# A change to a kernel

A Trainium2 kernel in raw Bass. Each change is traced through the code before it is run; then its result is given, and at the end why.

## The inputs

From the reference program:

~~~python
kernel_name = 'mk_gnn_resnorm_d4_gnn_r8_887f20'
~~~

The reference program's inputs, by name, type and shape:

~~~text
x: float32 [1250, 1024]
src: int32 [21250]
dst: int32 [21250]
L0_gnn_qmask: float32 [50, 60, 2]
L0_gnn_W1: float32 [1024, 512]
L0_gnn_b1: float32 [512]
L0_gnn_gate_w: float32 [4, 1024, 1]
L0_gnn_gate_b: float32 [4, 1]
L1_gnn_W_self0: float32 [1024, 1024]
L1_gnn_W_neigh0: float32 [1024, 1024]
L1_gnn_b0: float32 [1024]
L1_gnn_W_self1: float32 [1024, 1024]
L1_gnn_W_neigh1: float32 [1024, 1024]
L1_gnn_b1: float32 [1024]
L2_gnn_W: float32 [1024, 1024]
L2_gnn_a: float32 [1, 2048]
L3_gnn_W: float32 [1024, 1024]
L3_gnn_b: float32 [1024]
~~~

## The kernel

This version passes the check below. Parts that the changes do not touch are left out, as marked.

~~~python
import numpy as np
import concourse.bass as bass
from concourse import mybir
from contextlib import ExitStack
from dataclasses import dataclass
from itertools import accumulate
N, D, E = 1250, 1024, 21250
T = 125
NT = N // T
# ... lines 10 to 28 stand in the diff
X0_AT = [2 * k for k in range(8)]
X_FROM = 16
X_UNITS = 64
X_AT = [X_FROM + u * (NC - X_FROM) // X_UNITS for u in range(X_UNITS)]
X_END = [X_AT[8 * n + 7] for n in range(8)]
@dataclass
class Job:
    kind: str
    d: int = 0
    half: int = 0
    layer: int = 0
    w: int = -1
    second: bool = False
class Waiter:
    def __init__(self, eng):
        self.eng, self.seen = eng, {}
    def wait_ge(self, sem, v):
        if v > self.seen.get(id(sem), 0):
            self.eng.wait_ge(sem, v)
            self.seen[id(sem)] = v
def schedule():
    jobs = [Job("x1", n, w=0) for n in range(NT)]
    for k in range(4):
# ... lines 52 to 71 left out
def numbered(*kinds):
    at = [j for j, job in enumerate(JOBS) if job.kind in kinds]
    return at, {j: i for i, j in enumerate(at)}
# ... lines 75 to 80 left out
for _j, _job in enumerate(JOBS):
    if _job.w >= 0:
        LAST_X[_job.w] = _j
FIRST_X = {h: next(j for j, job in enumerate(JOBS) if job.w == h) for h in LAST_X}
# ... lines 85 to 97 left out
FI = {j: i for i, j in enumerate(FJ)}
PJ = [j for j, job in enumerate(JOBS) if job.kind in ("gate", "att", "kept", "loop") or job.second]
PI = {j: i for i, j in enumerate(PJ)}
J0 = {k: next(j for j, job in enumerate(JOBS) if job.kind == "gate" and job.layer == k) for k in range(4)}
# ... lines 102 to 133 left out
for _j, _job in enumerate(JOBS):
# ... lines 135 to 140 left out
ATT = [_j for _j, _job in enumerate(JOBS) if _job.kind == "att"]
# ... lines 142 to 157 left out
for _h in range(1, NH):
# ... lines 159 to 162 left out
    elif FIRST_X[_h] - _f <= 5:
# ... lines 164 to 166 left out
        if _slabs[_ring:]:
            SLAB_AT.setdefault(_f + 1, []).extend(_slabs[_ring:])
            LAST_SLABS.add(_f + 1)
# ... lines 170 to 174 left out
def banks():
    idle, had, held, bank, before = list(range(6)), [None] * 6, {}, {}, {}
    for j, job in enumerate(JOBS):
# ... lines 178 to 197 left out
for _j, _job in enumerate(JOBS):
    if _job.second:
        PARTNER[_j] = next(i for i, o in enumerate(JOBS) if o.kind in ("mean", "self") and o.kind != _job.kind
                           and (o.d, o.half, o.layer) == (_job.d, _job.half, _job.layer))
W2_AT = {}
for _j, _job in enumerate(JOBS):
    if _job.layer == 1 and _job.half == 0 and (_job.kind == "self" or (_job.kind == "z" and _job.d > 3)):
        W2_AT[_j] = len(W2_AT)
def r_uses():
    of, by, n = {}, {}, 0
    for j, job in enumerate(JOBS):
# ... lines 209 to 220 left out
def tail_groups():
    of, all_ = {}, [6 + i % 2 for i in range(3 * NT + 1)]
    amid = {}
    for j, job in enumerate(JOBS):
# ... lines 225 to 236 left out
        elif f in (0, 1, 2):
            what = ["x", "x"]
        else:
            what = []
        of[j] = []
        g = 0
        for w in what:
            b = 6 + job.d % 2 if w in ("row", "rows", "wc") else 6 + g % 2
            g += w not in ("row", "rows", "wc")
            of[j].append((len(all_), w, b))
            all_.append(b)
    return of, all_, amid
GROUPS, GROUP_BANK, AMID = tail_groups()
def tail_turn(j):
    return j + 3 + (finishes(j) == 1 and JOBS[j].d >= NT - 2)
TAIL_AT = {}
for _j in range(NT - 3, NJ):
    TAIL_AT.setdefault(tail_turn(_j), []).append(_j)
AMID_AT = {tail_turn(j) + 1: j for j in AMID}
TAIL_FIRST = {j for j in FJ if finishes(j) == 1 or finishes(j) == 0 and j + 3 < LAST_GATE}
def same_bank_before(i):
    return next((k for k in range(i - 1, -1, -1) if GROUP_BANK[k] == GROUP_BANK[i]), None)
# ... lines 259 to 265 stand in the diff
    AXX = mybir.AxisListType.X
    FMAX = 3.0e38
    def dram(name, shape, dt):
        return nc.dram_tensor(name, shape, dt, kind="Internal").ap()
    a_d = dram("a_d", (NT, 128, NT * T), i16)
    at_d = dram("at_d", (NT, 128, NT * T), i16)
    x_d = [dram(f"x_d{i}", (NT, 128, D), f32) for i in range(3)]
    xT_d = [xT] + [dram(f"xT_d{i}", (NT, 128, 8 * T), f32) for i in range(1, 4)]
    hT_d = dram("hT_d", (NT, 128, 8 * T), f32)
    yl_d = dram("yl_d", (NT, 128, HW), f32)
    ul_d = dram("ul_d", (NT, 128, HW), f32)
    m_d = dram("m_d", (NT, 128, NT * T), f32)
    WHALF = [W1]
    for wn, wsf in ((Wn0, Ws0), (Wn1, Ws1)):
        for f in range(2):
            WHALF += [wn[:, f * HW:(f + 1) * HW], wsf[:, f * HW:(f + 1) * HW]]
    for w in (W2, W3):
        WHALF += [w[:, f * HW:(f + 1) * HW] for f in range(2)]
    COLS3 = ((0, 4), (4, 8), (8, 10))
    ctx = ExitStack()
    with ctx:
        def sb(name, shape, dt, c=None):
            return (c or ctx).enter_context(nc.sbuf_tensor(name, shape, dt))
        def sem(name):
            return ctx.enter_context(nc.semaphore(name))
        te, ve, ac, po, sy = nc.tensor, nc.vector, nc.scalar, nc.gpsimd, nc.sync
# ... lines 292 to 300 left out
        half = sb("half", [128, 2 * NT], f32)
# ... lines 302 to 306 left out
        sm = sb("sm", [128, 16], f32)
        flags = sb("flags", [1, 2], i32)
        WC = sb("WC", [128, 2, 8], f32)
        WP = sb("WP", [128, 2, 2, 8], f32)
        GB = sb("GB", [128, 4], f32)
        PQ = [[sb(f"P{i}", [T, NT], f32), sb(f"Q{i}", [T, NT], f32)] for i in range(2)]
        RS = sb("RS", [T, NT], f32)
        st = sb("st", [T, NT, 12], f32)
        st4 = sb("st4", [T, 4, 6], f32)
        mv = sb("mv", [T, NT, 6], f32)
        bank = [ctx.enter_context(nc.psum_tensor(f"bank{i}", [128, HW], f32)) for i in range(8)]
        Zh = sb("Zh", [T, NT, HW], fr)
        Zl = sb("Zl", [T, NT, HW], fr)
        GF = sb("G", [128, NT, HW], f32)
        G = GF[0:T, :, :]
        GW = sb("GW", [128, 2, D], f32)
        B = sb("B", [128, HW], f32)
        GSF = sb("GSF", [128, D], bf)
        GS, GS2 = GSF[0:T, :], GSF[:, 0:HW]
        Mh = [sb("Mh0", [T, NT, T], fr)]
        Ml = [sb("Ml0", [T, NT, T], fr)]
        TF = [sb(f"Tt{i}", [128, NT * T], f32) for i in range(2)]
        Tt = [t[0:T, :].rearrange("p (a c) -> p a c", c=T) for t in TF]
        ArF = [sb(f"Ar{i}", [128, NT, T], i16) for i in range(2)]
        Ar = [t[0:T, :, :] for t in ArF]
# ... lines 332 to 341 stand in the diff
        oL = [sb(f"oL{i}", [T, BATCH, T + 1], bf, ca) for i in range(2)]
        zz = sb("zz", [128, HW], bf, ca)
        Af = [sb(f"Af{i}", [T, NT, T], f32, ca) for i in range(2)]
        AF16 = [sb(f"A16{i}", [128, NT, T], i16, ca) for i in range(2)]
        AT16 = [sb(f"AT16{i}", [128, NT, T], i16, ca) for i in range(2)]
        A16 = [t[0:T, :, :] for t in AF16]
        ca.close()
        Mh += [sb(f"Mh{i}", [T, NT, T], fr) for i in (1, 2)]
        Ml += [sb(f"Ml{i}", [T, NT, T], fr) for i in (1, 2)]
        RF = [sb(f"R{i}", [128, HW], f32) for i in range(4)]
        UF = [sb(f"U{i}", [128, HW], f32) for i in range(2)]
        R, U = [r[0:T, :] for r in RF], [u[0:T, :] for u in UF]
        XB = sb("XO", [128, 2 * D], f32)
        XF = [XB[:, i * D:(i + 1) * D] for i in range(2)]
        XO = [t[0:T, :] for t in XF]
        T3 = [TF[0][:], TF[1][:], XB[:, 0:NT * T]]
        Tt.append(XB[0:T, 0:NT * T].rearrange("p (a c) -> p a c", c=T))
        XT = [sb(f"XT{i}", [128, 8, T], f32) for i in range(2)]
        ZA = [(Zh[:, n, :], Zl[:, n, :]) for n in range(NT)]
        ZB = [(wh[n][0:T, :], wl[n][0:T, :]) for n in range(NSLOT)] + [(t[0:T, 0:HW], t[0:T, HW:2 * HW]) for t in XL]
        STG = [ws[0][:], ws[1][:]] + [TF[i // 2][:, (i % 2) * HW:(i % 2) * HW + HW] for i in range(4)] + [u[:] for u in UF] + \
            [GW[:, 1, f * HW:(f + 1) * HW] for f in range(2)] + [XB[:, f * HW:(f + 1) * HW] for f in range(2)]
        d_edge, d_gb, d_b = sem("d_edge"), sem("d_gb"), sem("d_b")
        d_stage = [sem(f"d_stage{i}") for i in range(12)]
        d_xs = [sem(f"d_xs{i}") for i in range(2)]
        d_ar = [sem(f"d_ar{i}") for i in range(2)]
        d_t = [sem(f"d_t{i}") for i in range(2)]
        d_m = [sem(f"d_m{i}") for i in range(3)]
        d_r = [sem(f"d_r{i}") for i in range(4)]
        d_gw = [sem(f"d_gw{i}") for i in range(2)]
        d_yl = [sem(f"d_yl{i}") for i in range(2)]
        d_ul = [sem(f"d_ul{i}") for i in range(2)]
        d_a = [sem(f"d_a{i}") for i in range(2)]
        d_at = [sem(f"d_at{i}") for i in range(2)]
        d_xt = [sem(f"d_xt{i}") for i in range(2)]
        d_xo = [sem(f"d_xo{i}") for i in range(2)]
        d_ol = [sem(f"d_ol{i}") for i in range(2)]
        d_or = [sem(f"d_or{i}") for i in range(2)]
        s_pad, s_p, s_zz = sem("s_pad"), sem("s_p"), sem("s_zz")
        s_pool0, s_flag, s_a16, s_ok, s_ol, s_ch, s_ev = (sem(n) for n in (
            "s_pool0", "s_flag", "s_a16", "s_ok", "s_ol", "s_ch", "s_ev"))
        s_deg, s_rstd = sem("s_deg"), sem("s_rstd")
        s_xh, s_xl, s_wh, s_wl = (sem(n) for n in ("s_xh", "s_xl", "s_wh", "s_wl"))
        s_tanh, s_sum, s_leak, s_exp, s_mul = (sem(n) for n in ("s_tanh", "s_sum", "s_leak", "s_exp", "s_mul"))
        s_mh, s_ml, s_half, s_diag = (sem(n) for n in ("s_mh", "s_ml", "s_half", "s_diag"))
        s_mm, s_ms, s_tt, s_te = (sem(n) for n in ("s_mm", "s_ms", "s_tt", "s_te"))
        s_zh, s_zl, s_g, s_post, s_pq = (sem(n) for n in ("s_zh", "s_zl", "s_g", "s_post", "s_pq"))
# ... lines 389 to 394 stand in the diff
        gS, gP = sem("gS"), sem("gP")
        own = {"v": 0, "a": 0, "p": 0}
        def chain(e, ins):
            own[e] += 1
            ins.then_inc(s_own[e], 1)
        def t_release(q, j):
            if j is None:
                return
            q.wait_ge(s_ml, m_done(j))
            if JOBS[j].kind == "att":
                q.wait_ge(s_half, JOBS[j].d + 1)
                m_stored(q, j)
        def m_stored(q, j):
            d = JOBS[j].d
            q.wait_ge(d_m[d % 3], 16 * (d // 3 + 1))
        def r_release(q, i):
            if i < 0:
                return
            j = R_BY[i]
            if j in W2_AT:
                q.wait_ge(s_w2, W2_AT[j] + 1)
            elif JOBS[j].kind == "gate" and JOBS[j].layer < 3:
# ... lines 417 to 426 left out
        def build_over(q):
            q.wait_ge(s_ch, NC)
# ... lines 429 to 477 left out
        def h_of(f, d):
            return next(j for j, job in enumerate(JOBS) if job.layer == 1 and job.second and (job.half, job.d) == (f, d))
# ... lines 480 to 489 left out
        def sync_program(_):
            q = Waiter(sy)
            def stage(g):
                h, k = divmod(g, 8)
                stage_free(q, g)
                sy.dma_start(STG[staging(g)], WHALF[h][k * 128:(k + 1) * 128, :]).then_inc(d_stage[staging(g)], 16)
            def load_bias(src, last):
                if last is not None:
                    q.wait_ge(s_post, PI[last] + 1)
                sy.dma_start(B[:], src.rearrange("(o c) -> o c", o=1).partition_broadcast(128)
                             .rearrange("p o c -> p (o c)")).then_inc(d_b, 16)
            def load_gate(k):
# ... lines 502 to 508 left out
                sy.dma_start(GW[:, k % 2, :], gw[k].rearrange("c o -> o c").partition_broadcast(128)
                             .rearrange("p o c -> p (o c)")).then_inc(d_gw[k % 2], 16)
            def load_r(i, src):
                r_release(q, i - 4)
                sy.dma_start(RF[i % 4][:], src).then_inc(d_r[i % 4], 16)
            def load(j):
                job = JOBS[j]
                if job.kind in ("x1", "z", "self"):
# ... lines 517 to 527 left out
                    sy.dma_start(xs[i % 2][:], src.rearrange("p (k n) -> p k n", k=8)).then_inc(d_xs[i % 2], 16)
                    return
                if job.kind == "mean" and job.d == 0:
                    f, l = job.half, job.layer - 1
                    prev = next((o for o in range(j - 1, -1, -1) if JOBS[o].second), None)
                    load_bias((b0, bb1)[l][f * HW:(f + 1) * HW], prev)
                if job.kind == "loop" and job.d == 0:
                    prev = next(o for o in range(j - 1, -1, -1) if o in PI)
                    load_bias(b3[job.half * HW:(job.half + 1) * HW], prev)
                if job.kind == "gate" and job.d == 5 and job.layer < 2:
                    load_gate(job.layer + 2)
                if job.kind == "kept":
                    t_release(q, T_BEFORE[j])
                    m_stored(q, ATT[job.d])
                    sy.dma_start(TF[t_slot(j)][:], m_d[job.d]).then_inc(d_t[t_slot(j)], 16)
# ... lines 543 to 558 left out
                sy.dma_start(ArF[i % 2][:], src).then_inc(d_ar[i % 2], 16)
            def store_left(d):
                q.wait_ge(s_pu, d + 1)
                q.wait_ge(d_ul[d % 2], 16 * (d // 2))
                sy.dma_start(ul_d[d], UF[d % 2][:]).then_inc(d_ul[d % 2], 16)
            def late(j):
                job = JOBS[j]
                if j == LAST_GATE + 2:
                    q.wait_ge(s_post, PI[J0[3]])
                    for i in range(2):
                        sy.dma_start(GW[:, i, :], a2[0:1, i * D:(i + 1) * D].partition_broadcast(128)
                                     .rearrange("p o c -> p (o c)")).then_inc(d_gw[i], 16)
                if j in W2_AT:
# ... lines 572 to 574 left out
                    sy.dma_start(RF[i % 4][:], W2[k * 128:(k + 1) * 128, h * HW:(h + 1) * HW]).then_inc(d_r[i % 4], 16)
                    return
                if j + 2 < NJ and JOBS[j + 2].kind == "att":
                    o = j + 2
                    q.wait_ge(s_mul, mul_done(o))
                    sy.dma_start(m_d[JOBS[o].d], T3[t_slot(o)]).then_inc(d_m[JOBS[o].d % 3], 16)
# ... lines 581 to 593 left out
                    load_r(R_OF[j][0], ul_d[d])
                elif R_OF[j]:
                    L = {2: 0, 3: 1, 4: 2}[job.layer]
                    x_stored(q, fin_of(L, d))
                    load_r(R_OF[j][0], x_d[L][d][:, f * HW:(f + 1) * HW])
            def result(j):
                if finishes(j) != 3:
                    return
                d, r = JOBS[j].d, R[R_OF[j][0] % 4]
                q.wait_ge(s_xr, d + 1)
                o = out[d * T:(d + 1) * T, HW:D]
                sy.dma_start(o[0:120, :], r[0:120, :]).then_inc(d_or[0], 16)
                sy.dma_start(o[120:T, :], r[120:T, :]).then_inc(d_or[1], 16)
            def store_x1(d):
                q.wait_ge(s_g, d + 1)
                q.wait_ge(d_yl[d % 2], 16 * (d // 2))
                sy.dma_start(yl_d[d], GF[:, d, :]).then_inc(d_yl[d % 2], 16)
            def store_counts(b):
                q.wait_ge(s_a16, b + 1)
                q.wait_ge(d_a[b % 2], 16 * (b // 2))
                sy.dma_start(a_d[b].rearrange("p (a c) -> p a c", c=T), AF16[b % 2][:]).then_inc(d_a[b % 2], 16)
                q.wait_ge(s_te, at_group(b, 2) + 1)
# ... lines 616 to 622 stand in the diff
            load(1)
            sy.dma_start(GB[:], gb.rearrange("k o -> o k").partition_broadcast(128).rearrange("p o k -> p (o k)")) \
                .then_inc(d_gb, 16)
            load_bias(b1, None)
            load_gate(0)
            load_gate(1)
            for b in range(NT):
                if b + 2 < NT:
                    load(b + 2)
                store_counts(b)
                if b == NT - 3:
                    load(J0[0])
                    load(J0[0] + 1)
            for d in range(NT - 1):
                store_x1(d)
            for j in range(NT - 1, NJ + 3):
                if j == J0[3]:
                    build_over(q)
                if j < NJ:
                    late(j)
                if j == J0[0]:
                    store_x1(NT - 1)
# ... lines 645 to 654 left out
        def tensor_program(_):
# ... lines 656 to 683 left out
            def attention_row(j):
# ... lines 685 to 691 left out
                te.transpose(bank[b][0:T, 0:T], PQ[0][1][:, d:d + 1].to_broadcast([T, T]), ident[0:T, 0:T]) \
# ... lines 693 to 703 left out
            def rows(i, b, which):
                q.wait_ge(s_q, which.stop)
                for n, d in enumerate(which):
                    m = te.transpose(bank[b][0:T, n * T:(n + 1) * T], PQ[0][0][:, d:d + 1].to_broadcast([T, T]),
# ... lines 708 to 713 left out
            def zeroed(b, stop):
                w = NT * (BLOCK[b][1] - BLOCK[b][0])
# ... lines 716 to 718 left out
            def chunk(c):
                lo_, hi_ = WIN[c]
                q.wait_ge(s_ol, c // BATCH + 1)
                q.wait_ge(s_ok, c + 1)
                for b in SPAN[c]:
                    if c == C_FIRST[b] and b >= 4:
                        q.wait_ge(s_ev, b - 3)
                    u, w = max(lo_, BLOCK[b][0]), min(hi_ + 1, BLOCK[b][1])
                    m = te.matmul(bank[b % 4][0:T, NT * (u - BLOCK[b][0]):NT * (w - BLOCK[b][0])],
                                  oL[c // BATCH % 2][:, c % BATCH, 0:T], oK[c % RING][:, NT * (u - lo_):NT * (w - lo_)],
                                  start=(c == C_FIRST[b]), stop=(c == C_LAST[b]), skip_group_check=True)
                m.then_inc(s_ch, 1)
            def build():
                q.wait_ge(s_pool0, 3)
                q.wait_ge(s_zz, 1)
                q.wait_ge(s_flag, 1)
                te.matmul(bank[7][0:1, 0:1], sm[0:T, 1:2], ones[0:T, 0:1], start=True, stop=True).then_inc(s_row, 1)
                q.wait_ge(s_flag, 2)
# ... lines 737 to 739 left out
                with nc.body("pe_chunks", valid_engines=[te.engine]):
                    for c in range(NC):
                        if c == NC - HINT:
# ... lines 743 to 757 left out
                with nc.body("pe_general", valid_engines=[te.engine]):
                    te.sem_inc(gP, 1)
                    for t in range(NT):
                        for b in range(3 * t, 3 * t + 3):
                            zeroed(b, False)
                            w = NT * (BLOCK[b][1] - BLOCK[b][0])
                            with te.Fori(0, NC) as c:
                                te.wait_ge(gS, 2)
                                te.sem_clear(gS)
                                te.matmul(bank[b % 4][0:T, 0:w], oL[0][:, 0, 0:T], oK[0][:, 0:w], start=False,
# ... lines 768 to 785 left out
            def m_product(j):
# ... lines 787 to 792 left out
                for n, s in enumerate(order):
# ... lines 794 to 815 left out
            def last_product():
# ... lines 817 to 824 left out
                for n, (u, w) in enumerate(PARTS):
# ... lines 826 to 845 left out
            def tail(j):
# ... lines 847 to 849 left out
                for i, what, b in GROUPS[j]:
# ... lines 851 to 859 left out
                    if what == "row":
                        q.wait_ge(s_post, PI[j] + 1)
                        col = PQ[(job.layer + 1) % 2][0]
                        te.transpose(bank[b][0:T, 0:T], col[:, job.d:job.d + 1].to_broadcast([T, T]), ident[0:T, 0:T]) \
                            .then_inc(s_tt, 1)
                        continue
                    if what == "wc":
                        q.wait_ge(s_wc, 1)
                        a, g = divmod(job.d, 2)
                        for k in range(4):
                            m = te.transpose(bank[b][:, k * 128:(k + 1) * 128],
                                             WC[:, a, 4 * g + k:4 * g + k + 1].to_broadcast([128, 128]), ident[:, :])
# ... lines 872 to 885 left out
            for j in range(NT - 1, NJ + 3):
# ... lines 887 to 900 left out
                if j == J0[0]:
                    q.wait_ge(s_flag, 3)
                    q.wait_ge(s_g, NT)
                    te.matmul(bank[5][0:1, 0:1], sm[0:T, 3:4], ones[0:T, 0:1], start=True, stop=True).then_inc(s_row, 1)
                if j == J0[0] + 4:
                    q.wait_ge(s_flag, 4)
                    big["v"] = te.value_load(flags[0:1, 1:2], min_val=0, max_val=T)
        def scalar_program(_):
# ... lines 909 to 948 left out
            def tanh(j, blocks):
# ... lines 950 to 953 left out
                q.wait_ge(s_pad, 6)
# ... lines 955 to 978 left out
            def exps(j):
                q.wait_ge(s_leak, JOBS[j].d + 1)
                ac.activation(Tt[t_slot(j)], Tt[t_slot(j)], ACT.Exp, scale=-1.0).then_inc(s_exp, 1)
            def z_upper(i, n, src, scale):
                if scale is None:
                    ac.copy(z_tile(i)[0], src).then_inc(s_zh, 1)
                else:
                    ac.activation(z_tile(i)[0], src, ACT.Copy, scale=scale[:, n:n + 1]).then_inc(s_zh, 1)
            def post(j):
# ... lines 988 to 1001 left out
                elif job.kind in ("att", "kept"):
# ... lines 1003 to 1006 left out
                    ac.activation(U[0], p, ACT.Relu, scale=RS[:, d:d + 1]).then_inc(s_elu, 1)
                    ac.activation(U[1], p, ACT.Exp, scale=RS[:, d:d + 1]).then_inc(s_elu, 1)
            def apply(j):
# ... lines 1010 to 1019 left out
                q.wait_ge(s_pad, 8)
# ... lines 1021 to 1031 left out
                chain("a", ac.activation(X[:, 0:HW], left, ACT.Identity, bias=m[:, 5:6], scale=m[:, 3:4]))
                ac.activation(X[:, HW:D], right, ACT.Identity, bias=m[:, 5:6], scale=m[:, 3:4]).then_inc(s_xo, 1)
# ... lines 1034 to 1036 left out
            def result(j):
# ... lines 1038 to 1041 left out
                ac.activation(G[:, d, :], G[:, d, :], ACT.Identity, bias=mv[:, d, 5:6], scale=mv[:, d, 3:4]) \
# ... lines 1043 to 1094 left out
            def counts(t):
                for n, (u, w) in enumerate(CUTS):
# ... lines 1097 to 1105 left out
            def counts_whole(t):
# ... lines 1107 to 1109 left out
                q.wait_ge(s_pad, 2)
                ac.copy(A16[t % 2], Af[t % 2][:]).then_inc(s_a16, 1)
            def counts_turned(t):
                for n, (u, w) in enumerate(COLS3):
# ... lines 1114 to 1117 left out
                    q.wait_ge(s_pad, 4)
                    ac.activation(AT16[t % 2][0:T, u:w, :], bank[6 + i % 2][0:T, 0:(w - u) * T]
                                  .rearrange("p (a c) -> p a c", c=T), ACT.Copy, accum_out=DEG3[:, t, n:n + 1]).then_inc(s_te, 1)
            ac.dma_start(ei[:, 1, :], ed).then_inc(d_edge, 16)
# ... lines 1122 to 1128 left out
            for t in range(NT):
# ... lines 1130 to 1135 left out
                if t == 1:
                    q.wait_ge(s_pad, 4)
                    slab_split(q, 5)
                    for i in range(2):
                        ac.copy(TF[i][96:128, :], zz[96:128, 0:1].to_broadcast([32, NT * T])).then_inc(s_pad, 1)
# ... lines 1141 to 1197 left out
        def vector_program(_):
            q = Waiter(ve)
            big = {}
            def mine():
                q.wait_ge(s_own["v"], own["v"])
            def slab(g):
                q.wait_ge(s_wh, g + 1)
                ve.tensor_tensor(wl[g % NSLOT][:], STG[staging(g)], wh[g % NSLOT][:].bitcast(f32), ALU.subtract) \
                    .then_inc(s_wl, 1)
            def second(j):
                job = JOBS[j]
                if job.kind in ("x1", "z", "self"):
# ... lines 1210 to 1215 left out
                    ve.tensor_tensor(xl[i % 2][:], xs[i % 2][:], xh[i % 2][:].bitcast(f32), ALU.subtract).then_inc(s_xl, 1)
# ... lines 1217 to 1219 left out
                if job.kind in ("mean", "loop"):
                    M = Ar[AI[j] % 2]
                    with ve.If(big["v"] > 0):
                        ve.tensor_tensor(Ml[i % 3][:], M[:], Mh[i % 3][:].bitcast(f32), ALU.subtract).then_inc(s_ml, 1)
                    with ve.Else():
                        ve.sem_inc(s_ml, 1)
                else:
                    M = Tt[t_slot(j)]
                    ve.tensor_tensor(Ml[i % 3][:], M[:], Mh[i % 3][:].bitcast(f32), ALU.subtract).then_inc(s_ml, 1)
            def second_part(j, part):
                i, blocks = MI[j], blocks_of(j, part)
                q.wait_ge(s_mh, m_done(j) - (part == EARLY))
                ve.tensor_tensor(Ml[i % 3][:, blocks, :], Tt[t_slot(j)][:, blocks, :],
                                 Mh[i % 3][:, blocks, :].bitcast(f32), ALU.subtract).then_inc(s_ml, 1)
            def times(j, part=None):
# ... lines 1235 to 1237 left out
                if job.kind == "gate":
                    q.wait_ge(s_tanh, e_early(j) if part == EARLY else e_done(j))
                    ve.tensor_tensor(t[:, blocks, :], t[:, blocks, :], Ar[a % 2][:, blocks, :], ALU.mult).then_inc(s_mul, 1)
                else:
                    q.wait_ge(s_exp, job.d + 1)
                    ve.scalar_tensor_tensor(t, t, FMAX, Ar[a % 2][:], ALU.min, ALU.mult).then_inc(s_mul, 1)
            def edge(j):
# ... lines 1245 to 1247 left out
                elif job.kind == "loop":
                    a = AI[j]
                    q.wait_ge(d_ar[a % 2], 16 * (a // 2 + 1))
                    ve.tensor_tensor(Ar[a % 2][:, job.d, :], Ar[a % 2][:, job.d, :], ident[0:T, 0:T], ALU.add) \
                        .then_inc(s_diag, 1)
            def leak(j):
                t = Tt[t_slot(j)]
                q.wait_ge(s_sum, JOBS[j].d + 1)
                ve.scalar_tensor_tensor(t, t, 0.1, t, ALU.mult, ALU.max).then_inc(s_leak, 1)
            def row_scale(j):
                d = JOBS[j].d
                q.wait_ge(s_row, 2 + d + 1)
                chain("v", ve.tensor_scalar(RS[:, d:d + 1], bank[6 + d % 2][0:T, 0:1], 1e-5, None, ALU.add))
# ... lines 1261 to 1268 left out
            def z_lower(i, n, src, scale):
                zh, zl = z_tile(i)
                q.wait_ge(s_zh, i + 1)
                if scale is None:
                    ve.tensor_tensor(zl, src, zh.bitcast(f32), ALU.subtract).then_inc(s_zl, 1)
                else:
                    ve.scalar_tensor_tensor(zl, src, scale[:, n:n + 1], zh.bitcast(f32), ALU.mult,
                                            ALU.subtract).then_inc(s_zl, 1)
            def gates(i, src, slot, last):
# ... lines 1278 to 1281 left out
                ve.tensor_tensor_reduce(out=GS[:, 0:HW], in0=src, in1=GW[0:T, slot, HW:D], scale=1.0, scalar=0.0,
                                        op0=ALU.mult, op1=ALU.add, accum_out=PQ[slot][1][:, n:n + 1]).then_inc(s_q, 1)
                q.wait_ge(s_q, i + 1)
                ins = ve.tensor_tensor_reduce(out=GS[:, 0:HW], in0=src, in1=GW[0:T, slot, 0:HW], scale=1.0, scalar=0.0,
                                              op0=ALU.mult, op1=ALU.add, accum_out=PQ[slot][0][:, n:n + 1])
# ... lines 1287 to 1293 left out
            def stats(j, right):
# ... lines 1295 to 1303 left out
                ve.tensor_scalar(m[:, 2:3], m[:, 1:2], 1e-5, None, ALU.add).then_inc(s_post, 1)
            def apply_right(j):
                d, r = JOBS[j].d, R[R_OF[j][0] % 4]
                q.wait_ge(s_rstd, FI[j] + 1)
                ve.tensor_scalar(r, r, mv[:, d, 3:4], mv[:, d, 5:6], ALU.mult, ALU.add).then_inc(s_xr, 1)
            def last_post():
# ... lines 1310 to 1314 left out
                for n, (a, b) in enumerate(PARTS):
                    p = bank[LAST_BANKS[n]][0:T, :]
                    q.wait_ge(s_part, n + 1)
                    chain("v", ve.scalar_tensor_tensor(u[:, a:b], p[:, a:b], D3[:, d:d + 1], B[0:T, a:b], ALU.mult, ALU.add))
                    mine()
                    chain("v", ve.scalar_tensor_tensor(R[r % 4][:, a:b], u[:, a:b], 0.0, R[r % 4][:, a:b], ALU.max, ALU.add))
# ... lines 1321 to 1327 left out
                ve.tensor_scalar(m[:, 2:3], m[:, 1:2], 1e-5, None, ALU.add).then_inc(s_post, 1)
                chain("v", ve.tensor_scalar(m[:, 4:5], m[:, 1:2], 1e-5, -0.5, ALU.add, ALU.mult))
# ... lines 1330 to 1332 left out
                chain("v", ve.tensor_scalar(m[:, 4:5], m[:, 3:4], m[:, 3:4], m[:, 4:5], ALU.mult, ALU.mult))
                mine()
                chain("v", ve.tensor_scalar(m[:, 3:4], m[:, 4:5], 1.5, m[:, 3:4], ALU.add, ALU.mult))
                mine()
                ve.tensor_scalar(m[:, 5:6], m[:, 0:1], m[:, 3:4], -1.0, ALU.mult, ALU.mult).then_inc(s_rstd, 1)
                apply_right(j)
            def after_apply(j):
# ... lines 1340 to 1347 left out
                chain("v", ve.tensor_tensor_reduce(out=GS[:], in0=XO[i % 2][:], in1=GW[0:T, 0, :], scale=1.0, scalar=0.0,
                                                   op0=ALU.mult, op1=ALU.add, accum_out=PQ[0][1][:, d:d + 1]))
                mine()
                ve.tensor_tensor_reduce(out=GS[:], in0=XO[i % 2][:], in1=GW[0:T, 1, :], scale=1.0, scalar=0.0,
                                        op0=ALU.mult, op1=ALU.add, accum_out=PQ[0][0][:, d:d + 1]).then_inc(s_pq, 1)
            def post(j):
# ... lines 1354 to 1360 left out
                elif job.kind == "gate":
# ... lines 1362 to 1365 left out
                    ve.scalar_tensor_tensor(G[:, d, :], p, DIS[:, d:d + 1], G[:, d, :], ALU.mult, ALU.add).then_inc(s_g, 1)
# ... lines 1367 to 1379 left out
                elif job.kind in ("mean", "self"):
# ... lines 1381 to 1390 left out
                    chain("v", ve.scalar_tensor_tensor(u, pa, DEGI[:, d:d + 1], B[0:T, :], ALU.mult, ALU.add))
                    mine()
                    if job.layer == 1:
                        ve.tensor_tensor(u, u, ps, ALU.add).then_inc(s_post, 1)
                        return
                    chain("v", ve.tensor_tensor(u, u, ps, ALU.add))
# ... lines 1397 to 1399 left out
                    if job.half == 0:
                        ve.tensor_tensor(G[:, d, :], u, R[r % 4], ALU.add).then_inc(s_post, 1)
                    else:
                        chain("v", ve.tensor_tensor(R[r % 4], u, R[r % 4], ALU.add))
                        stats(j, R[r % 4])
                elif job.kind in ("att", "kept"):
# ... lines 1406 to 1409 left out
                    chain("v", ve.scalar_tensor_tensor(U[0], U[1], 1.0, U[0], ALU.min, ALU.add))
# ... lines 1411 to 1414 left out
                    ins = ve.scalar_tensor_tensor(o, U[0], -1.0, R[r % 4], ALU.add, ALU.add)
# ... lines 1416 to 1420 left out
                elif job.kind == "loop":
# ... lines 1422 to 1429 left out
                    chain("v", ve.scalar_tensor_tensor(u, p, D3[:, d:d + 1], B[0:T, :], ALU.mult, ALU.add))
# ... lines 1431 to 1434 left out
                    ins = ve.scalar_tensor_tensor(o, u, 0.0, R[r % 4], ALU.max, ALU.add)
                    if f == 0:
# ... lines 1437 to 1440 left out
                        else:
                            for n, (a, b) in enumerate(PARTS):
# ... lines 1443 to 1446 left out
            def w2_step(j):
# ... lines 1448 to 1452 left out
                for i in range(2):
                    q.wait_ge(d_gw[i], 16 * 3)
                    mine()
                    ins = ve.tensor_tensor_reduce(out=GS2[:], in0=RF[r % 4][:], in1=GW[:, i, h * HW:(h + 1) * HW], scale=1.0, scalar=0.0,
                                                  op0=ALU.mult, op1=ALU.add, accum_out=WP[:, h, i, k:k + 1])
# ... lines 1458 to 1461 left out
                if g == 15:
                    q.wait_ge(s_w2, g + 1)
                    mine()
                    ve.tensor_tensor(WC[:], WP[:, 0, :, :], WP[:, 1, :, :], ALU.add).then_inc(s_wc, 1)
            def x1_post(d):
                q.wait_ge(s_mm, d + 1)
                q.wait_ge(d_b, 16)
                q.wait_ge(d_gw[0], 16)
                q.wait_ge(s_zz, 1 + NT)
                if d:
                    q.wait_ge(s_p, d)
                ve.tensor_tensor(G[:, d, :], bank[BANK[d]][0:T, :], B[0:T, :], ALU.add).then_inc(s_g, 1)
                q.wait_ge(s_g, d + 1)
                gates(d, G[:, d, :], 0, s_p)
            def large():
                mine()
                chain("v", ve.reduce_max(sm[0:T, 2:3], DEG[:], AXX))
                mine()
                ve.tensor_scalar(sm[0:T, 3:4], sm[0:T, 2:3], 4096.0, None, ALU.is_gt).then_inc(s_flag, 1)
            def large_known():
                q.wait_ge(s_row, 2)
                ve.tensor_copy(flags[0:1, 1:2], bank[5][0:1, 0:1]).then_inc(s_flag, 1)
                q.wait_ge(s_flag, 4)
# ... lines 1485 to 1514 stand in the diff
            def low_part(i):
                if i >= 2:
# ... lines 1517 to 1523 stand in the diff
                    q.wait_ge(s_ch, c - RING + 1)
                n = NT * (WIN[c][1] + 1 - WIN[c][0])
                ve.tensor_scalar(oK[c % RING][:, 0:n], iot[:, 0:n], kb[:, c:c + 1], None, ALU.is_equal).then_inc(s_ok, 1)
            def build():
                q.wait_ge(s_flag, 2)
                v = ve.value_load(flags[0:1, 0:1], min_val=0, max_val=T)
                before, mark = dict(q.seen), dict(own)
                with ve.If(v < 1):
                    for c in range(HEAD, NC):
                        if c % BATCH == 0:
                            low_part(c // BATCH)
                        key_part(c)
                        for g in range(8):
                            if c == X_AT[g] - 6:
                                slab(g)
                        for n in range(NT - 1):
                            if c == X_AT[8 * n] - 8 if n < 8 else c == NC - 8:
                                second(n)
                        for n in range(7):
                            if c == X_END[n] + RING:
                                x1_post(n)
                        if c == C_LAST[14] + 12:
                            degrees(0, 5)
                        if c in (150, 155, 160):
                            d = (150, 155, 160).index(c)
                            z_lower(d, d, G[:, d, :], DIS)
                after, q.seen = q.seen, before
                own.update(mark)
# ... lines 1552 to 1557 stand in the diff
                    for t in range(NT):
                        for b in range(3 * t, 3 * t + 3):
                            w = NT * (BLOCK[b][1] - BLOCK[b][0])
# ... lines 1561 to 1569 stand in the diff
                        if t < 7:
                            x1_post(t)
                        if t == 5:
                            degrees(0, 5)
                        if t == 8:
                            for d in range(3):
                                z_lower(d, d, G[:, d, :], DIS)
                q.seen = {k: min(n, after.get(k, 0)) for k, n in q.seen.items()}
                x1_post(7)
                second(NT - 1)
                for d in range(3, 5):
                    z_lower(d, d, G[:, d, :], DIS)
                degrees(5, NT)
                times(J0[0], EARLY)
                x1_post(8)
                second_part(J0[0], EARLY)
                large()
                for d in range(5, NT - 1):
                    z_lower(d, d, G[:, d, :], DIS)
                x1_post(NT - 1)
            def degrees(u, w):
                q.wait_ge(s_te, at_group(w - 1, 2) + 1)
                chain("v", ve.reduce_sum(DEG[:, u:w], DEG3[:, u:w, :], AXX))
                mine()
                chain("v", ve.tensor_scalar(DD[:, 0, u:w], DEG[:, u:w], 1.0, None, ALU.max))
                chain("v", ve.tensor_scalar(DD[:, 1, u:w], DEG[:, u:w], 1.0, None, ALU.add))
# ... lines 1596 to 1655 left out
        def gpsimd_program(_):
            q = Waiter(po)
            def mine():
                q.wait_ge(s_own["p"], own["p"])
            def rsqrt(o, v, tmp, exponent):
                chain("p", po.tensor_tensor(o, v, exponent, ALU.pow))
                mine()
                chain("p", po.tensor_tensor(tmp, o, o, ALU.mult))
                mine()
                chain("p", po.tensor_tensor(tmp, tmp, v, ALU.mult))
                mine()
                chain("p", po.tensor_scalar(tmp, tmp, -0.5, 1.5, ALU.mult, ALU.add))
                mine()
                return po.tensor_tensor(o, o, tmp, ALU.mult)
            def ahead(j):
# ... lines 1671 to 1676 left out
                if job.layer == 1:
# ... lines 1678 to 1680 left out
                    po.tensor_tensor(UF[d % 2][:], RF[r[0] % 4][:], RF[r[1] % 4][:], ALU.add).then_inc(s_pu, 1)
                else:
                    q.wait_ge(s_zl, 3 * NT + d + 1)
                    q.wait_ge(s_post, PI[j] + 1)
                    po.tensor_tensor(G[:, d, :], R[r[0] % 4], G[:, d, :], ALU.add).then_inc(s_pu, 1)
            def second(j):
# ... lines 1687 to 1692 left out
                if d >= 2:
                    q.wait_ge(s_row, 2 + d - 1)
                chain("p", po.tensor_tensor(s, t[:, 0:5, :], t[:, 5:10, :], ALU.add))
                mine()
                chain("p", po.tensor_tensor(s[:, 0:2, :], s[:, 0:2, :], s[:, 2:4, :], ALU.add))
                mine()
                po.tensor_tensor(s[:, 0, :], s[:, 0, :], s[:, 4, :], ALU.add).then_inc(s_half, 1)
            def soon(j):
                if finishes(j) is None:
                    return
                i = FI[j]
                m = mv[:, JOBS[j].d, :]
                if i >= NT:
                    q.wait_ge(s_xo, i - NT + 1)
                q.wait_ge(s_post, PI[j] + 1)
                if j == NJ - 1:
                    po.tensor_tensor(m[:, 3:4], m[:, 2:3], half[0:T, 0:1], ALU.pow).then_inc(s_root, 1)
                    return
                chain("p", rsqrt(m[:, 3:4], m[:, 2:3], m[:, 4:5], half[0:T, 0:1]))
                mine()
                po.tensor_scalar(m[:, 5:6], m[:, 0:1], m[:, 3:4], -1.0, ALU.mult, ALU.mult).then_inc(s_rstd, 1)
            def rsqrt_degrees(u, w, n):
# ... lines 1715 to 1721 stand in the diff
            po.affine_select(out=ident[:], in_=ident[:], compare_op=ALU.not_equal, fill=1.0, base=0,
                             pattern=[[-1, 128]], channel_multiplier=1).then_inc(s_pool0, 1)
# ... lines 1724 to 1732 stand in the diff
                for i in FIRST_AT.get(j, []):
                    second(i)
                if j == J0[0]:
                    build_over(q)
                    q.wait_ge(s_deg, 4)
                    for i, t in enumerate(XF):
                        po.memset(t[96:128, :], 0.0).then_inc(s_pad, 1)
                        q.wait_ge(s_pad, 7 + i)
                if j < NJ:
                    ahead(j)
                    soon(j)
        block = ctx.enter_context(nc.Block())
        block.tensor(tensor_program)
        block.vector(vector_program)
        block.scalar(scalar_program)
        block.gpsimd(gpsimd_program)
        block.sync(sync_program)
_OUTS = [((N, D), "float32")]
def kernel(**inputs):
    import numpy as _np
    import concourse.bacc as _bacc
    from concourse import mybir as _mybir
    from concourse.bass_utils import run_bass_kernel_spmd as _run
# ... lines 1756 to 1769 stand in the diff
        "W2": get["L2_gnn_W"], "a2": get["L2_gnn_a"], "W3": get["L3_gnn_W"], "b3": get["L3_gnn_b"],
    }
    args, named = [], {}
    for name, a in arrays.items():
        a = _np.ascontiguousarray(a)
        named[f"in_{name}"] = a
        args.append(nc.dram_tensor(f"in_{name}", a.shape, _mybir.dt.from_np(a.dtype), kind="ExternalInput").ap())
    o = nc.dram_tensor("out_0", _OUTS[0][0], _mybir.dt.float32, kind="ExternalOutput").ap()
    gnn_program(nc, *args, o)
    r = _run(nc, [named], core_ids=[0])
    return r.results[0]["out_0"]
~~~

## The check

Each version is built for the chip and then run in the instruction-level simulator with its race detector on. The run must end, and the outputs must be finite and agree with the reference within bounds. A version can fail by a data race, a semaphore race, a deadlock, NaN or inf, wrong values, a read of memory that it has not written, or a refusal by the build. The simulator fills memory that was never written with NaN and refuses most reads of bytes that still belong to an earlier tile. The race detector takes semaphore waits and drains, with what follows from them, as order. Queue order serves between TensorE's matmuls and transposes, except in the row-tile case below; on another engine it does not order a compute instruction's write after an earlier compute instruction's read, whatever the distance. It also counts as data races, when nothing orders them, two engines on one PSUM bank and 32-partition quadrant, reads included; two matmuls from different row tiles of one tiling mode into one bank and quadrant; and two Pool instructions in which different Q7 cores both read or both write the same 16 partitions, the cores being counted from each operand's start partition. A wait on an engine's compute instruction covers its earlier compute instructions. Most reads of SBUF or PSUM bytes last written under another tensor's name are refused, padding included.

## Change 1, to the kernel above

~~~diff
--- before.py
+++ after.py
@@ -10,19 +10,21 @@
 NC = E // T
 HW = 512
 PER = E // N
-MARGIN = 250
+REACH = 18
 RING = 8
 BATCH = 10
 HEAD = 4
 HINT = 30
 PAIRS = (T + 1) // 2
+ZERO = NT * REACH
+WHOLE = 12582912.0
 NSLOT = 8
 PARTS = ((0, HW // 2), (HW // 2, HW))
 CUTS = ((0, 42), (42, 84), (84, 125))
 BLOCK = [(T * b + u, T * b + w) for b in range(NT) for u, w in CUTS]
 NB = len(BLOCK)
 KEYS = 42 * NT
-WIN = [(max(0, (T * c - MARGIN) // PER), min(N - 1, (T * c + T - 1 + MARGIN) // PER)) for c in range(NC)]
+WIN = [(round((T * c + T // 2) / PER) - REACH, round((T * c + T // 2) / PER) + REACH) for c in range(NC)]
 SPAN = [[b for b in range(NB) if BLOCK[b][0] <= hi and lo < BLOCK[b][1]] for lo, hi in WIN]
 C_FIRST = [min(c for c in range(NC) if b in SPAN[c]) for b in range(NB)]
 C_LAST = [max(c for c in range(NC) if b in SPAN[c]) for b in range(NB)]
@@ -259,7 +261,7 @@
 STORES = [j for j in range(NJ) if any(w not in ("row", "rows", "wc") for _, w, _ in GROUPS[j])]
 WC_GROUPS = [i for j in range(NJ) for i, w, _ in GROUPS[j] if w == "wc"]
 STORE = {j: i for i, j in enumerate(STORES)}
-def gnn_program(nc, xT, x, es, ed, win, W1, b1, gw, gb, Ws0, Wn0, b0, Ws1, Wn1, bb1, W2, a2, W3, b3, out):
+def gnn_program(nc, xT, x, es, ed, W1, b1, gw, gb, Ws0, Wn0, b0, Ws1, Wn1, bb1, W2, a2, W3, b3, out):
     f32, fr, bf, f16 = mybir.dt.float32, mybir.dt.float32r, mybir.dt.bfloat16, mybir.dt.float16
     i16, i32 = mybir.dt.int16, mybir.dt.int32
     ALU, ACT = mybir.AluOpType, mybir.ActivationFunctionType
@@ -332,10 +334,7 @@
         PB = sb("PB", [T, NT, T], f32)
         ca = ExitStack()
         ei = sb("ei", [T, 2, NC], i32, ca)
-        ef = sb("ef", [T, 2, NC], f32, ca)
-        wn_ = sb("wn_", [T, 3, NC], i16, ca)
-        wt = sb("wt", [T, 2, NC], f32, ca)
-        hi, lo, key, kb = (sb(n, [T, NC], f32, ca) for n in ("hi", "lo", "key", "kb"))
+        mid, off, hi, lo, key, kb = (sb(n, [T, NC], f32, ca) for n in ("mid", "off", "hi", "lo", "key", "kb"))
         lo16 = sb("lo16", [T, NC, 2], f16, ca)
         iot = sb("iot", [T, KEYS], f16, ca)
         oK = [sb(f"oK{i}", [T, KEYS], bf, ca) for i in range(RING)]
@@ -389,6 +388,7 @@
         s_xr = sem("s_xr")
         s_xo, s_relu, s_rs, s_elu, s_w2, s_wc = (sem(n) for n in ("s_xo", "s_relu", "s_rs", "s_elu", "s_w2", "s_wc"))
         s_row, s_q, s_pu = (sem(n) for n in ("s_row", "s_q", "s_pu"))
+        s_whole = sem("s_whole")
         s_part = sem("s_part")
         s_root = sem("s_root")
         s_own = {n: sem(f"s_own_{n}") for n in ("v", "a", "p")}
@@ -616,7 +616,6 @@
                 q.wait_ge(d_at[b % 2], 16 * (b // 2))
                 sy.dma_start(at_d[b].rearrange("p (a c) -> p a c", c=T), AT16[b % 2][:]).then_inc(d_at[b % 2], 16)
             sy.dma_start(ei[:, 0, :], es).then_inc(d_edge, 16)
-            sy.dma_start(wn_[:], win.rearrange("p (a c) -> p a c", a=3)).then_inc(d_edge, 16)
             load(0)
             for g in range(8):
                 stage(g)
@@ -1485,30 +1484,31 @@
                 big["v"] = ve.value_load(flags[0:1, 1:2], min_val=0, max_val=T)
             def prologue():
                 ve.memset(zz[:], 0.0).then_inc(s_zz, 1)
-                q.wait_ge(d_edge, 48)
-                chain("v", ve.tensor_copy(ef[:], ei[:]))
-                mine()
-                chain("v", ve.tensor_tensor(wt[:, 0, :], wn_[:, 0, :], ef[:, 1, :], ALU.subtract))
-                chain("v", ve.tensor_tensor(wt[:, 1, :], ef[:, 1, :], wn_[:, 1, :], ALU.subtract))
-                mine()
-                chain("v", ve.reduce_max(sm[0:T, 0:1], wt[:].rearrange("p a c -> p (a c)"), AXX))
-                mine()
-                ve.tensor_scalar(sm[0:T, 1:2], sm[0:T, 0:1], 0.0, None, ALU.is_gt).then_inc(s_flag, 1)
-                chain("v", ve.tensor_scalar(hi[:], ef[:, 0, :], 1.0 / T, -62.0 / T, ALU.mult, ALU.add))
-                mine()
-                chain("v", ve.tensor_scalar(lo[:], hi[:], 12582912.0, None, ALU.add))
-                mine()
-                chain("v", ve.tensor_scalar(hi[:], lo[:], -12582912.0, None, ALU.add))
+                for t in AF16 + AT16:
+                    ve.memset(t[96:128, :, :], 0.0).then_inc(s_pad, 1)
+                q.wait_ge(s_pool0, 1)
+                chain("v", ve.tensor_scalar(mid[:], iot[:, ZERO:ZERO + NC], float(T) / PER, float(T // 2) / PER, ALU.mult,
+                                            ALU.add))
+                mine()
+                chain("v", ve.tensor_scalar(mid[:], mid[:], WHOLE, -WHOLE, ALU.add, ALU.add))
+                mine()
+                q.wait_ge(d_edge, 32)
+                chain("v", ve.tensor_tensor(off[:], ei[:, 1, :], mid[:], ALU.subtract))
+                mine()
+                chain("v", ve.tensor_tensor_reduce(out=key[:], in0=off[:], in1=off[:], scale=1.0, scalar=0.0, op0=ALU.mult,
+                                                   op1=ALU.max, accum_out=sm[0:T, 0:1]))
+                mine()
+                ve.tensor_scalar(sm[0:T, 1:2], sm[0:T, 0:1], REACH * REACH + 0.5, None, ALU.is_gt).then_inc(s_flag, 1)
+                chain("v", ve.tensor_scalar(hi[:], ei[:, 0, :], 1.0 / T, -62.0 / T, ALU.mult, ALU.add))
+                mine()
+                chain("v", ve.tensor_scalar(hi[:], hi[:], WHOLE, -WHOLE, ALU.add, ALU.add))
                 mine()
                 q.wait_ge(s_row, 1)
                 ve.tensor_copy(flags[0:1, 0:1], bank[7][0:1, 0:1]).then_inc(s_flag, 1)
-                chain("v", ve.scalar_tensor_tensor(lo[:], hi[:], -float(T), ef[:, 0, :], ALU.mult, ALU.add))
-                chain("v", ve.scalar_tensor_tensor(key[:], ef[:, 1, :], float(NT), hi[:], ALU.mult, ALU.add))
-                mine()
-                chain("v", ve.tensor_copy(lo16[:], lo[:].unsqueeze(2).to_broadcast([T, NC, 2])))
-                chain("v", ve.tensor_tensor(kb[:], key[:], wn_[:, 2, :], ALU.subtract))
-                mine()
-                q.wait_ge(s_pool0, 1)
+                chain("v", ve.scalar_tensor_tensor(lo16[:], hi[:].unsqueeze(2).to_broadcast([T, NC, 2]), -float(T),
+                                                   ei[:, 0, :].unsqueeze(2).to_broadcast([T, NC, 2]), ALU.mult, ALU.add))
+                chain("v", ve.scalar_tensor_tensor(kb[:], off[:], float(NT), hi[:], ALU.mult, ALU.add))
+                mine()
                 low_part(0)
                 for c in range(HEAD):
                     key_part(c)
@@ -1517,7 +1517,7 @@
                     q.wait_ge(s_ch, BATCH * (i - 1))
                 ve.tensor_tensor(oL[i % 2][:].rearrange("p c (l k) -> p c l k", k=2),
                                  lo16[:, BATCH * i:BATCH * (i + 1), :].unsqueeze(2).to_broadcast([T, BATCH, PAIRS, 2]),
-                                 iot[:, 0:2 * PAIRS].rearrange("p (l k) -> p l k", k=2).unsqueeze(1)
+                                 iot[:, ZERO:ZERO + 2 * PAIRS].rearrange("p (l k) -> p l k", k=2).unsqueeze(1)
                                  .to_broadcast([T, BATCH, PAIRS, 2]), ALU.is_equal).then_inc(s_ol, 1)
             def key_part(c):
                 if c >= RING:
@@ -1552,6 +1552,9 @@
                 with ve.Else():
                     q.wait_ge(s_ol, 1)
                     q.wait_ge(s_ok, HEAD)
+                    ve.scalar_tensor_tensor(lo[:], hi[:], -float(T), ei[:, 0, :], ALU.mult, ALU.add).then_inc(s_whole, 1)
+                    ve.scalar_tensor_tensor(key[:], ei[:, 1, :], float(NT), hi[:], ALU.mult, ALU.add).then_inc(s_whole, 1)
+                    ve.wait_ge(s_whole, 2)
                     for g in range(8):
                         slab(g)
                     second(0)
@@ -1561,9 +1564,9 @@
                             with ve.Fori(0, NC) as c:
                                 ve.wait_ge(gP, 1)
                                 ve.sem_clear(gP)
-                                ve.tensor_scalar(oL[0][:, 0, 0:T], iot[:, 0:T], lo[:, bass.ds(c, 1)], None,
+                                ve.tensor_scalar(oL[0][:, 0, 0:T], iot[:, ZERO:ZERO + T], lo[:, bass.ds(c, 1)], None,
                                                  ALU.is_equal).then_inc(gS, 1)
-                                ve.tensor_scalar(oK[0][:, 0:w], iot[:, 0:w], float(NT * BLOCK[b][0]), key[:, bass.ds(c, 1)],
+                                ve.tensor_scalar(oK[0][:, 0:w], iot[:, 0:w], float(NT * BLOCK[b][0] + ZERO), key[:, bass.ds(c, 1)],
                                                  ALU.add, ALU.is_equal).then_inc(gS, 1)
                         if t < 8:
                             second(t + 1)
@@ -1715,7 +1718,7 @@
                 q.wait_ge(s_deg, n)
                 rsqrt(DR[:, :, u:w], DD[:, :, u:w], DT[:, :, u:w], half[0:T, :].rearrange("p (a c) -> p a c", a=2)[:, :, u:w]) \
                     .then_inc(s_deg, 1)
-            po.iota(iot[:], [[1, KEYS]], base=0, channel_multiplier=0, allow_small_or_imprecise_dtypes=True) \
+            po.iota(iot[:], [[1, KEYS]], base=-ZERO, channel_multiplier=0, allow_small_or_imprecise_dtypes=True) \
                 .then_inc(s_pool0, 1)
             chain("p", po.memset(ident[:], 0.0))
             mine()
@@ -1724,9 +1727,6 @@
             po.memset(ones[:], 1.0).then_inc(s_pool0, 1)
             chain("p", po.memset(half[:], -0.5))
             mine()
-            for i, t in enumerate(AF16 + AT16):
-                po.memset(t[96:128, :, :], 0.0).then_inc(s_pad, 1)
-                q.wait_ge(s_pad, i + 1)
             rsqrt_degrees(0, 5, 1)
             rsqrt_degrees(5, NT, 3)
             for j in range(NT - 1, NJ + 3):
@@ -1756,14 +1756,11 @@
     nc = _bacc.Bacc("TRN2", target_bir_lowering=False, num_devices=1, dynamic_dma_scratch_size=4096)
     get = {k: _np.asarray(v) for k, v in inputs.items()}
     x = get["x"]
-    win = _np.array([[lo for lo, hi in WIN], [hi for lo, hi in WIN], [NT * lo for lo, hi in WIN]], _np.int16)
-    win = _np.tile(win.reshape(1, 3 * NC), (T, 1))
     arrays = {
         "xT": x.reshape(NT, T, 8, 128).transpose(0, 3, 2, 1).reshape(NT, 128, 8 * T),
         "x": _np.pad(x, ((0, 3), (0, 0))),
         "es": get["src"].reshape(NC, T).T,
         "ed": get["dst"].reshape(NC, T).T,
-        "win": win,
         "W1": get["L0_gnn_W1"], "b1": get["L0_gnn_b1"], "gw": get["L0_gnn_gate_w"], "gb": get["L0_gnn_gate_b"],
         "Ws0": get["L1_gnn_W_self0"], "Wn0": get["L1_gnn_W_neigh0"], "b0": get["L1_gnn_b0"],
         "Ws1": get["L1_gnn_W_self1"], "Wn1": get["L1_gnn_W_neigh1"], "bb1": get["L1_gnn_b1"],
~~~

### Trace

1. Hunks in order.
 - Constants: MARGIN goes; REACH=18, ZERO=180 and WHOLE are new; WIN is redefined, so SPAN, C_FIRST and C_LAST shift.
 - Signature and arrays lose `win`.
 - Tensors: `ef`, `wn_`, `wt` go; `mid`, `off` come.
 - New semaphore `s_whole`.
 - Sync loses the `wn_` load, and the `d_edge` wait drops from 48 to 32.
 - The Vector prologue is rewritten and gains four `s_pad` memsets.
 - `low_part` and the general loop index `iot` from ZERO; `lo` and `key` are built in the Else.
 - Pool iota base becomes -180; Pool loses its pad memsets and their waits.

2. WIN by hand.
 - c=0: 62/17=3.65, so mid 4 and window -14..22. c=85: 10687/17=628.6, so 629 and 611..647. c=169: 21187/17=1246.3, so 1246 and 1228..1264.
 - Does a negative lo index outside `oK`? `chunk` uses `u = max(lo_, BLOCK[b][0])` = 0, and columns start at NT*(0+14)=140. w=min(23,42)=23 gives end 370.
 - At the last chunk w=min(1265,1250)=1250, end 10*22=220.
 - `key_part` writes n=370 columns, inside KEYS=420. No index leaves its tensor.

3. Is every PSUM column of a block written? Windows are 37 nodes wide and step by about 7.35, and they overhang both ends, so each node is met. The first matmul of a block carries `start`, which clears the bank's bits in the written quadrants. Later ones overwrite where the bit is clear and add where it is set, as the Trainium skill's PSUM page states. A block is at most 42*10=420 columns, one bank.

4. Key alignment. `kb = off*NT + hi` with off=dst-mid and hi 0..9. The column wanted is NT*(dst-lo_)+hi = NT*(off+18)+hi = kb+180. With base -180, iot[kb+180]=kb. For |off|≤18, kb runs -180..189, exactly columns 0..369. All are integers below 2048, exact in f16.

5. Does the device `mid` equal Python's round? `iot[:, ZERO:ZERO+NC]` is columns 180..349, values 0..169. It is multiplied by 125/17, 62/17 is added, and then comes +WHOLE-WHOLE.
 - A tie would need an odd multiple of 1/2; with denominator 17 the nearest approach is 1/34=0.029, and the fp32 error near 1246 is about 1e-4. The roundings agree.
 - The fused add and subtract needs fp32 rounding between the two ops. The VectorE page gives each slice an fp32 ALU, so the first sum is rounded at 1.5*2^23, where the spacing is 1.
 - `hi`: (src-62)/125 has no tie; src=0 gives -0.496, so 0, and src=124 gives 0.496, so 0. `lo` is 0..124, exact in f16.

6. The flag. `tensor_tensor_reduce` with op0 mult and op1 max puts max off² in sm column 0, seeded 0. Threshold 324.5: off=18 gives 324 and passes, 19 gives 361 and trips. `out=key` is allocated f32 [T,NC] like `off`. Any edge outside the window sends the whole build to the general path, so such data costs time, not correctness.

7. Operand types. `ei` int32 enters tensor_tensor and scalar_tensor_tensor beside f32. The Vector engine converts integers to fp32, exact below 2^24; ids are under 1250. Outputs are f32 or f16, all operands in SBUF starting at partition 0, so no quadrants differ. `lo16` gets [T,NC,2] from two broadcasts of the same shape.

8. Order in the prologue. iota → `q.wait_ge(s_pool0, 1)` → mid → mine → mid in place → mine → `d_edge` 32 → off → mine → reduce → mine → flag. The two surviving edge loads are `es` on sync and `ed` on scalar, 16 each, so 32 is full completion. `hi` is chained and mined before and after the in-place rounding. `lo16` and `kb` are followed by `mine()` before `low_part(0)` and `key_part`. Nothing reads an unwritten byte.

9. `low_part` reads iot[180:306] = 0..125, 126 values, matching `oL` width T+1. General loop: iot[180:305] = 0..124 against `lo`. iot[i]+NT*B0+180 = i+NT*B0 against `key`=10*dst+hi, the old meaning. `lo` and `key` are both written in the Else, and `ve.wait_ge(s_whole, 2)` precedes the loops. The earlier write of `key` was mined. Both increments come from Vector, once only.

10. `s_pad`. Vector now gives 1..4 with no waits between. Are waits for 2 or 4 ambiguous? One engine makes all four, and a wait on a compute instruction covers its earlier compute instructions. `counts_whole` waits for 2 and then writes A16; the turned copies wait for 4. Scalar's 5 and 6 come after `q.wait_ge(s_pad, 4)`. Pool's 7 comes after `s_deg` 4, which needs DD from Vector after `s_te` of the last tile, issued by scalar after t=1. So 5 and 6 precede 7. Pool's removed waits for 1..4 guarded only its own memsets; its later `q.wait_ge(s_pad, 7 + i)` is still fresh.

11. Do the padded rows reach the sync store in time? Store waits on `s_a16`, raised by scalar after `s_pad` 2; the AT16 store waits on `s_te` after `s_pad` 4. Partitions 96..127 are a legal start and count for Vector. Scalar's write over rows 96..124 follows the same wait.

12. Overlay shift. The sizes of the ca tensors added up to 42124 B and now add up to 39744 (5440 in place of 7820 before lo16). Later tensors total 48480, so space does not grow.
 - New neighbours: zz now lies for the most part under the last Ml, and U0 now meets AF16[0]. U1 now meets it too.
 - Is U0 written before AF16 is stored? Its printed Vector and Scalar users are posts of later layers, whose counts, or the matrices made of them, are reloaded from a_d, at_d or m_d; staging into U rests on `stage_free`, left out.
 - zz: Scalar's reads end in increments 5 and 6, waited by `q.wait_ge(s_pad, 6)`; TensorE's reads precede `s_ch` NC.
 - The body of `build_over` past its first line is left out; old overlays needed those waits too.

13. Did C_LAST move where vector waits? For block 14 (584..625) the old condition 125c<10875 gives c≤86; the new one 125c<10860.5 also gives 86. Other blocks shift by at most one chunk. `s_ev` for b-3 refers to a block finished long before, since a window of 37 meets at most two blocks. No cycle appears in the printed lines.

14. Semaphore and argument counts: one more semaphore; the array order after dropping `win` matches the signature. Unseen lines could still name MARGIN or `ef`; nothing printed does.

15. Weighing: no fault was found. The riskiest new access is Vector's memset of AF16/AT16 rows 96..127 against Scalar's writes and the stores, closed by `q.wait_ge(s_pad, 2)` and `q.wait_ge(s_pad, 4)`. Residual doubt lies in the shifted overlay, whose guards are partly unseen, and in the fused rounding. The forecast is that the version passes.

Verdict before the run: it passes the check (chance of passing: 82 in 100).

### Result

The version passed the check. It also gave the right result on a Trainium2 chip.

## Why change 1 passed

A near version failed with a data race:

~~~text
RaceCondition: Single-core race (core 0)
READ(half) without proper synchronization with prior op WRITE(half) which is Pool instruction #10, but this READ is only synchronized with Pool instructions through #9.
Prior Instruction I-16775 :  PL Memset out=[dt.float32@half_set:[[20, 128], [1, 20]]] mode=Const constant=3204448256  update:S[s_own_p]++1
Current Instruction I-16777 :  PL TensorTensor wait:S[s_deg]>=1 out=[dt.float32@DD1_set:[[20, 125], [10, 2], [1, 5]]] in=[dt.float32@DD0_set:[[20, 125], [10, 2], [1, 5]], dt.float32@half_set:[[20, 125], [10, 2], [1, 5]]] op=AluOpType.pow  update:S[s_own_p]++1
  F
~~~

From that version to this one:

~~~diff
--- before.py
+++ after.py
@@ -1727,4 +1727,5 @@
             po.memset(ones[:], 1.0).then_inc(s_pool0, 1)
             chain("p", po.memset(half[:], -0.5))
+            mine()
             rsqrt_degrees(0, 5, 1)
             rsqrt_degrees(5, NT, 3)
~~~

The change deletes the Pool loop `po.memset(t[96:128, :, :], 0.0).then_inc(s_pad, 1)` with its `q.wait_ge(s_pad, i + 1)`. By the check's rule, a wait on an engine's compute instruction covers its earlier compute instructions. Those waits therefore also ordered `chain("p", po.memset(half[:], -0.5))` before `rsqrt_degrees(0, 5, 1)`. With the loop gone, the `mine()` after that memset is the only printed order between it and the first `ALU.pow`, which reads `half` as its exponent.

The near version lacks exactly that `mine()`. Its message pairs I-16775, the Pool Memset of `half_set`, with I-16777, the Pool `pow` that reads it. The only wait shown on I-16777 is `S[s_deg]>=1`. The `chain("v", ...)` calls show that degree work is Vector's, and the message says the read is synchronized with Pool only through #9, while the memset is #10. In this version `mine()` waits for `own["p"]`, which includes the memset.

The rule comes from the check and the message: queue order does not order a Pool read after a Pool write. The GPSIMD page names the stale read for partitions that a different core wrote. Both operands here start at partition 0, so each core reads its own partitions, and the page does not settle that case. This version's chip run was right; the near version on a chip: not run.

The Vector memsets of the same padding rows are held by `q.wait_ge(s_pad, 2)` and `q.wait_ge(s_pad, 4)`.

The trace in hindsight. The forecast was right, but the trace never examined the `half` memset, where the near version broke. Step 10 decided the removed block and is false where it says "Pool's removed waits for 1..4 guarded only its own memsets" of the padding: they also covered the earlier memset of `half`, and `mine()` now does that alone. Its other orders on `s_pad` hold. The window, tie and key counts recompute as given, and so do the sums of tensor sizes: 7820 to 5440 bytes, 42124 to 39744. Step 12 rested on the left-out bodies of `stage_free` and `build_over`, and step 14 on unseen lines naming nothing removed; the pass settles both for this version, and the fused rounding too.

To carry over. When a block of same-engine instructions and waits is removed, list every earlier write that those waits also covered, and find the wait that still orders each before its first reader, Pool reading its own memset included.
